# A change to a kernel

A Trainium2 kernel in raw Bass for eight cores. Each change is traced through the code before it is run; then its result is given, and at the end why.

## The inputs

From the reference program:

~~~python
kernel_name = 'mk_recurrent_d1_jaxref_2048_f9881f'
def setup_inputs(seed: int = 0):
    np.random.seed(seed)
    _w = jnp.asarray
    def _L0_attn_setup():
        import jax, jax.numpy as jnp
        import numpy as np
        H = 16
        KVH = 4
        D = 128
        HID = 2048
        EPS = 1e-06
        GROUPS = H // KVH
        def elu_plus_one(x):
            return jax.nn.elu(x) + 1.0
        def _repeat_kv(x, b, s):
            x = x.reshape(b, s, KVH, 1, D)
            x = jnp.broadcast_to(x, (b, s, KVH, GROUPS, D))
            return x.reshape(b, s, H * D)
        def _split_heads(x, b, s, nh):
            return x.reshape(b, s, nh, D).transpose(0, 2, 1, 3)
        key = jax.random.key(seed)
        ks = jax.random.split(key, 8)
        s = 0.02
        return {'hidden_states': jax.random.normal(ks[0], (2, 4096, HID), jnp.float32), 'Wq': jax.random.normal(ks[1], (H * D, HID), jnp.float32) * s, 'bq': jnp.zeros((H * D,), jnp.float32), 'Wk': jax.random.normal(ks[2], (KVH * D, HID), jnp.float32) * s, 'bk': jnp.zeros((KVH * D,), jnp.float32), 'Wv': jax.random.normal(ks[3], (KVH * D, HID), jnp.float32) * s, 'bv': jnp.zeros((KVH * D,), jnp.float32), 'Wo': jax.random.normal(ks[4], (HID, H * D), jnp.float32) * s}
    _L0_attn_in = _L0_attn_setup()
    def _L0_ffn_setup():
        import jax, jax.numpy as jnp
        import numpy as np
        @jax.custom_vjp
        def ste_sign(x):
            return jnp.sign(x)
        def _ste_fwd(x):
            return (jnp.sign(x), None)
        def _ste_bwd(_, g):
            return (g,)
        ste_sign.defvjp(_ste_fwd, _ste_bwd)
        D_MODEL = 2048
        D_HIDDEN = 8192
        key = jax.random.key(seed)
        k_x, k_up, k_dn = jax.random.split(key, 3)
        x = jax.random.normal(k_x, (2, 2048, D_MODEL), dtype=jnp.float32)
        up_weight = jax.random.normal(k_up, (D_HIDDEN, D_MODEL), dtype=jnp.float32) * 0.02
        down_weight = jax.random.normal(k_dn, (D_MODEL, D_HIDDEN), dtype=jnp.float32) * 0.02
        up_scale = jnp.ones((D_HIDDEN,), dtype=jnp.float32)
        down_scale = jnp.ones((D_MODEL,), dtype=jnp.float32)
        output_scale = jnp.ones((1,), dtype=jnp.float32)
        return {'x': x, 'up_weight': up_weight, 'down_weight': down_weight, 'up_scale': up_scale, 'down_scale': down_scale, 'output_scale': output_scale}
    _L0_ffn_in = _L0_ffn_setup()
    _d = {
        "L0_attn_hidden_states": _L0_attn_in["hidden_states"],
        "L0_attn_Wq": _L0_attn_in["Wq"],
        "L0_attn_bq": _L0_attn_in["bq"],
        "L0_attn_Wk": _L0_attn_in["Wk"],
        "L0_attn_bk": _L0_attn_in["bk"],
        "L0_attn_Wv": _L0_attn_in["Wv"],
        "L0_attn_bv": _L0_attn_in["bv"],
        "L0_attn_Wo": _L0_attn_in["Wo"],
        "L0_ffn_up_weight": _L0_ffn_in["up_weight"],
        "L0_ffn_down_weight": _L0_ffn_in["down_weight"],
        "L0_ffn_up_scale": _L0_ffn_in["up_scale"],
        "L0_ffn_down_scale": _L0_ffn_in["down_scale"],
        "L0_ffn_output_scale": _L0_ffn_in["output_scale"],
    }
    _x0 = _d["L0_attn_hidden_states"]
    _d["L0_attn_hidden_states"] = jax.random.normal(jax.random.fold_in(jax.random.key(seed), 1), (4, 4096, 2048), dtype=_x0.dtype)
    del _x0
    return _d
~~~

## The kernel

This version passes the check below. Parts that the changes do not touch are left out, as marked.

~~~python
import numpy as np
from contextlib import ExitStack
import concourse.bass as bass
import concourse.mybir as mybir
from concourse.bass_utils import run_bass_kernel_spmd
F32 = mybir.dt.float32
BF16 = mybir.dt.bfloat16
FP8 = mybir.dt.float8e4
AF = mybir.ActivationFunctionType
ALU = mybir.AluOpType
B, S, DM, H, KVH, DH = 4, 4096, 2048, 16, 4, 8192
KD = KVH * 128
# ... lines 13 to 15 left out
T = S // 2
NSUB = S // 128
NOWN = T // 128
NG = DM // 512
KB = 1024
NQ = H // 2
# ... lines 22 to 28 stand in the diff
W1 = dict(p1="a11", p2="a12", p3="s4", p4="a22", p5="s1", p6="s2", p7="s3")
X1 = dict(p1="b11", p2="b21", p3="b22", p4="t4", p5="t1", p6="t2", p7="t3")
# ... lines 31 to 43 stand in the diff
def build():
    nc = bass.Bass("TRN2", target_bir_lowering=False)
# ... lines 46 to 50 left out
    wo_pre = ext("wo_pre", [4, 128, 8 * 1024])
    up_pre = ext("up_pre", [HC, 128, DM])
    dn_pre = ext("dn_pre", [NJ, 128, 4 * 1024])
# ... lines 54 to 62 left out
    aS = ext("aS", [14, 128, 8 * 512], "Internal", BF16)
    hS = ext("hS", [4, 14, 128, 8 * 512], "Internal", BF16)
    wS = ext("wS", [4, 7, 128, 8 * 1024], "Internal", FP8)
    sS = ext("sS", [T // 128, NG, 128, 512], "Internal", BF16)
    with ExitStack() as top:
        def sem(name):
            return top.enter_context(nc.semaphore(name))
# ... lines 70 to 88 left out
        r0 = sb("r0", [128, 7 * 16 * KB // 2], BF16)
        r1 = sb("r1", [128, 92 * KB // 2], BF16)
        def part(slab, kb0, nbytes, dt):
            b0 = int(kb0 * KB)
            piece = slab[:, b0 // 2:(b0 + nbytes) // 2]
            return piece if dt == BF16 else piece.bitcast(dt)
# ... lines 95 to 105 left out
        bk_bc = part(r1, 88, 2 * KB, F32)
        bv_bc = part(r1, 90, 2 * KB, F32)
        BUNPOS = dict(a11=0, a12=1, a21=2, s1=2, a22=3, s2=4, s3=5, s4=6)
        def bun(g, name):
# ... lines 110 to 120 stand in the diff
        hst_blocks = part(r1, 59, 4 * KB, BF16)
        hst_sums = part(r1, 63, 8 * KB, BF16)
        a11 = [part(r1, 71, 2 * KB, BF16), part(r1, 89, 2 * KB, BF16)]
        c_s1 = part(r1, 73, 4 * KB, F32)
# ... lines 125 to 129 left out
        rec = [part(r1, 38 + 2 * i, 2 * KB, F32) for i in range(2)]
        e_q = part(r1, 85, 4 * KB, F32)
        hr = [part(r1, k, 8 * KB, BF16) for k in (28, 0, 42, 14)]
        acc1 = ([part(r0, 96 + 2 * i, 2 * KB, F32) for i in range(8)] +
# ... lines 134 to 140 stand in the diff
        s_ld = [part(r0, 56 + i, KB, BF16) for i in range(4)]
        t_g = ([part(r0, 80 + 2 * i, 2 * KB, F32) for i in range(4)] +
               [part(r1, 81 + 2 * i, 2 * KB, F32) for i in range(4)])
        x_ld = [part(r0, 88 + 2 * i, 2 * KB, F32) for i in range(4)]
        with ExitStack() as pa:
            ps_tr = [pa.enter_context(nc.psum_tensor(f"ps_tr{i}", [128, DM], BF16))
                     for i in range(2)]
            ps_k = pa.enter_context(nc.psum_tensor("ps_k", [128, 512], F32))
            ps_v = pa.enter_context(nc.psum_tensor("ps_v", [128, 512], F32))
            ps_kv = pa.enter_context(nc.psum_tensor("ps_kv", [128, KD], F32))
            ps_ks = pa.enter_context(nc.psum_tensor("ps_ks", [128, KVH], F32))
        PA = top.enter_context(nc.psum_tensor("psA", [128, 1024], F32))
        PB = top.enter_context(nc.psum_tensor("psB", [128, 1024], F32))
# ... lines 154 to 156 left out
        CHAIN = dict(p1=PA, p2=PA, p6=PB, p7=PB, p4=PB, p5=PC, p3=PC)
        BK = [PA[:, 0:512], PA[:, 512:1024], PB[:, 0:512], PB[:, 512:1024],
# ... lines 159 to 171 left out
        xn_s = sem("xn_s")
# ... lines 173 to 188 left out
        p_s = {p: sem(f"{p}_s") for p in PROD1}
# ... lines 190 to 204 left out
        rel_s = sem("rel_s")
        hsum_s = sem("hsum_s")
        a11_out = [sem(f"a11_out{i}") for i in range(2)]
        blk_out = sem("blk_out")
        sum_out = sem("sum_out")
        j_in = sem("j_in")
        jsg_s = sem("jsg_s")
        jt_s = sem("jt_s")
        j_out = sem("j_out")
        wo_in = [sem(f"wo_in{i}") for i in range(4)]
        wot_s = sem("wot_s")
        h_in = [sem(f"h_in{i}") for i in range(4)]
        hused_s = sem("hused_s")
        wd_in = [sem(f"wd_in{i}") for i in range(8)]
        wused_s = sem("wused_s")
        mm2_s = sem("mm2_s")
# ... lines 221 to 227 stand in the diff
        t1_s = sem("t1_s")
        tmul_s = sem("tmul_s")
# ... lines 230 to 232 left out
        y_out = [sem(f"y_out{i}") for i in range(8)]
        def xn_dst(st):
            if st < NOWN:
                half = r0[:, (st // 8) * 16384:(st // 8 + 1) * 16384]
# ... lines 237 to 241 left out
            tile = [a11[g % 2], hst("a22"), hst("a12"), hst("a21")][r // 2]
            return tile[:, (r % 2) * 512:(r % 2 + 1) * 512]
# ... lines 244 to 258 stand in the diff
                if st == 0:
                    e.wait_ge(ident_s, 2)
                if st >= 2:
                    e.wait_ge(fm_s, st - 1)
                for dc in range(DC):
                    mm = e.transpose(ps_tr[st % 2][:, dc * 128:(dc + 1) * 128],
                                     xn_tm[st % 3][:, dc * 128:(dc + 1) * 128], ident[:])
                mm.then_inc(tr_s, 1)
            def kv_sum(st):
# ... lines 268 to 272 left out
                for kh in range(KVH):
                    first = st == 0 and kh == 0
                    final = st == NSUB - 1 and kh == KVH - 1
                    cols = slice(kh * 128, (kh + 1) * 128)
# ... lines 277 to 386 left out
            def bank_free(stage, pi, tq, b):
                k = group(stage, pi, tq)
                if k == 0:
                    if b == 0:
                        e.wait_ge(rel_s, 4 * (NU - 1) + 1)
                        e.wait_ge(attn_s, 8 * NQ)
                    elif b == 2:
                        e.wait_ge(c21_s, NPAIR)
                    elif b == 4:
                        e.wait_ge(c12_s, NPAIR)
# ... lines 397 to 413 stand in the diff
                            e.wait_ge(wo_in[WOPOS[p]], 64)
                        else:
                            e.wait_ge(wot_s, dict(p5=4, p6=8, p7=12, p4=16)[p])
                    return wo_b[WOPOS[p]]
                i = pi * 4 + kt
                if tq == 0:
                    e.wait_ge(wd_in[i % 8], 16 * (i // 8 + 1))
                return wd[i % 8]
            def bank_product(b, h, w, first, final):
                tt, piece = b // 2, b % 2
                for c in range(8):
                    mm = e.matmul(
                        BK[b],
                        hr[h % 4][:, c * 512 + tt * 128:c * 512 + (tt + 1) * 128],
                        w[:, c * 1024 + piece * 512:c * 1024 + (piece + 1) * 512],
                        start=(first and c == 0), stop=(final and c == 7))
                return mm
            for stage in range(2):
                n_kt = KT[stage]
                for k in range(14):
# ... lines 434 to 447 stand in the diff
                        e.wait_ge(h_in[h % 4], 16 * (h // 4 + 1))
                        w = second_operand(stage, pi, tq, kt)
                        for b in range(8):
                            if kt == 0:
                                bank_free(stage, pi, tq, b)
                            mm = bank_product(b, h, w, kt == 0, kt == n_kt - 1)
                            if kt == n_kt - 1:
                                mm.then_inc(mm2_s, 1)
                            elif b == 7:
                                mm.then_inc(hused_s, 1)
        def vector_program(e):
# ... lines 459 to 482 left out
            def x_sum(k):
                quarter, which = k // 4, k % 4
                cols = slice(quarter * 2048, (quarter + 1) * 2048)
                def q(name):
                    return x_block(name)[:, cols]
                if k == 0:
                    e.wait_ge(vps_s, NOWN)
# ... lines 490 to 495 stand in the diff
                    op = e.tensor_tensor(q("t1"), q("b12"), q("b11"), ALU.subtract)
                elif which == 2:
                    op = e.tensor_tensor(q("t2"), q("b22"), q("t1"), ALU.subtract)
                else:
                    op = e.tensor_tensor(q("t4"), q("b21"), q("t2"), ALU.subtract)
# ... lines 501 to 609 left out
            def attn_mult(g, r):
                n = 8 * g + r
                e.wait_ge(rec_s, n + 1)
                e.wait_ge(pm_s, n + 1)
                if r == 0 and g >= 2:
                    e.wait_ge(a11_out[g % 2], 16 * (g // 2))
                if r == 2 and g >= 1:
                    e.wait_ge(blk_out, 16 * g)
                    e.wait_ge(hsum_s, 4 * g)
                e.tensor_tensor(attn_dst(n), PM[:, :], rec[n % 2], ALU.mult).then_inc(attn_s, 1)
            w_sums(0)
            for g in range(NPAIR):
# ... lines 622 to 640 left out
                if old is not None:
                    attn_mult(old, 4)
# ... lines 643 to 652 stand in the diff
                    h_sums_first(old)
                if NQ < g < NPAIR - 1:
# ... lines 655 to 669 left out
            def wo_sum(k):
                which, cols = k // 4, slice(k % 4 * 2048, (k % 4 + 1) * 2048)
                b11, b21, b12, b22, t2, t1 = [w[:, cols] for w in wo_b]
                if which == 0:
                    if k == 0:
                        e.wait_ge(wo_in[0], 64)
                        e.wait_ge(wo_in[2], 64)
                    op = e.tensor_tensor(t1, b12, b11, ALU.subtract)
                elif which == 1:
                    if k == 4:
                        e.wait_ge(wo_in[3], 64)
                    e.wait_ge(wot_s, k - 3)
                    op = e.tensor_tensor(t2, b22, t1, ALU.subtract)
                elif which == 2:
                    op = e.tensor_tensor(b12, b22, b12, ALU.subtract)
                else:
                    if k == 12:
                        e.wait_ge(mm2_s, 8 * group(0, 2, 0))
                    e.wait_ge(wot_s, k - 7)
                    op = e.tensor_tensor(b21, b21, t2, ALU.subtract)
                op.then_inc(wot_s, 1)
            def finish(n):
                k, t = n % 4, t_g[n % 8]
# ... lines 693 to 768 stand in the diff
                e.wait_ge(aggr, st + 1)
                if st >= 4:
# ... lines 771 to 773 left out
                e.activation(rstd[sl][:], lnv[sl][:], AF.Exp, scale=-0.5).then_inc(rstd_s, 1)
            def ln_apply(st):
                e.wait_ge(negmr_s, st + 1)
                if st >= 3:
# ... lines 778 to 783 stand in the diff
            e.dma_start(bk_bc, bk_d[0:1, :].broadcast_to([128, KD])).then_inc(smalls_in, 16)
            e.dma_start(bv_bc, bv_d[0:1, :].broadcast_to([128, KD])).then_inc(smalls_in, 16)
# ... lines 786 to 790 left out
            for st in range(NSUB):
                if st + 3 < NSUB:
                    ln_rstd(st + 3)
                e.wait_ge(kneg_s, st + 1)
# ... lines 795 to 800 stand in the diff
                    e.wait_ge(sk_s, NSUB)
                elif g <= NQ:
                    e.wait_ge(sq_s, 4 * (g - 1) + 3)
                else:
                    e.wait_ge(rel_s, 4 * (g - 1 - NQ) + 3)
                e.copy(c_s1, PA[:, :]).then_inc(s1_s, 1)
            def copy_c11(g):
                e.wait_ge(p_s["p2"], g + 1)
# ... lines 809 to 822 left out
            def recip(g, r):
# ... lines 824 to 829 left out
                e.activation(rec[n % 2], rec[n % 2], AF.Exp, scale=-1.0).then_inc(rec_s, 1)
            def sign_w(g, half):
                if half == 0:
# ... lines 833 to 846 stand in the diff
                    e.wait_ge(p_s["p2"], g + 1)
                    e.wait_ge(a11_out[g % 2], 16 * (g // 2))
                    e.wait_ge(hsum_s, 4 * (g - 1))
                    op = e.activation(a11[g % 2], PA[:, :], AF.Relu, scale=usc[:, f:f + 1])
                else:
# ... lines 852 to 855 left out
                    op = e.activation(hst(["a11", "a22", "a12", "a21"][k]), CQ[k], AF.Relu,
                                      scale=usc[:, f:f + 1])
                op.then_inc(rel_s, 1)
            for g in range(NPAIR):
                old = g - 1 if 1 <= g <= NQ else None
# ... lines 861 to 871 left out
                if old is not None:
                    recip(old, 7)
                if NQ <= g + 1 < NPAIR:
                    sign_w(g + 1, 0)
                if g >= NQ:
# ... lines 877 to 884 stand in the diff
                    exp_q(g, 1)
                    recip(g, 2)
                    exp_q(g, 2)
                else:
                    relu(g, 1)
# ... lines 890 to 896 stand in the diff
                    y_out[n % 8], 16)
            for stage in range(2):
                for tq in range(2):
                    for b in range(8):
                        pos = tq * 8 + b
                        e.wait_ge(mm2_s, 8 * group(stage, 0, tq) + b + 1)
                        if stage == 0:
                            if pos == 8:
                                e.wait_ge(blk_out, 16 * NPAIR)
# ... lines 906 to 912 stand in the diff
                        e.wait_ge(tmul_s, n + 1)
                        e.activation(t_g[n % 8], t_g[n % 8], AF.Silu,
                                     scale=os_bc[:]).then_inc(silu_s, 1)
# ... lines 916 to 919 left out
        def gpsimd_program(e):
            for i in range(4):
                cols = slice(i * 4 * KD, (i + 1) * 4 * KD)
# ... lines 923 to 928 left out
            for i in range(4):
                cols = slice(i * 4 * KD, (i + 1) * 4 * KD)
                e.dma_start(wvb[:, cols], wv_cm[:, cols]).then_inc(wv_in[i], 16)
            def load_w(g):
# ... lines 933 to 940 left out
                else:
                    e.wait_ge(p_s["p3"], g - 1 if g <= NQ + 1 else g - 2)
                for half in range(2):
                    if g < NQ:
                        src = wq_pre[g + half * NQ, :, :]
                    else:
# ... lines 947 to 976 stand in the diff
                if g == NQ:
                    load_w(NQ + 1)
                elif g > NQ and g + 2 < NPAIR:
# ... lines 980 to 1012 stand in the diff
                e.dma_start(s_ld[k], sS[tok, nn, :, :]).then_inc(s_in[k], 16)
                e.dma_start(x_ld[k], x_own[tok * 128:(tok + 1) * 128, cols]).then_inc(xr_in[k], 16)
            def residual(n):
# ... lines 1016 to 1018 left out
                e.tensor_tensor(t, t, x_ld[k], ALU.add).then_inc(yadd_s, 1)
# ... lines 1020 to 1025 left out
        def sync_program(e):
            def x_load(st):
                sl = st % 3
                src = x_own if st < NOWN else x_oth
                rows = (st % NOWN) * 128
                if st >= 3:
# ... lines 1032 to 1037 stand in the diff
            e.wait_ge(wk_in[3], 16)
            x_load(2)
            e.wait_ge(wv_in[1], 16)
            for st in range(NSUB):
                if st == 1:
# ... lines 1043 to 1048 stand in the diff
                else:
                    i = g - NQ
                    dst = hS[i // 8, b0:b0 + nb, :, i % 8 * 512:(i % 8 + 1) * 512]
                return dst.rearrange("b p n -> p b n")
            def a11_store(g):
                if g < NQ:
                    e.wait_ge(attn_s, 8 * g + 2)
                else:
                    e.wait_ge(rel_s, 4 * (g - NQ) + 1)
                e.dma_start(act_view(g, 12, 2), a11[g % 2].rearrange(
                    "p (b n) -> p b n", b=2)).then_inc(a11_out[g % 2], 16)
            def blocks_store(g):
                if g < NQ:
                    e.wait_ge(attn_s, 8 * g + 6)
                else:
                    e.wait_ge(rel_s, 4 * (g - NQ) + 3)
                e.dma_start(act_view(g, 0, 4), hst_blocks.rearrange(
                    "p (b n) -> p b n", b=4)).then_inc(blk_out, 16)
            def sums_store(g):
# ... lines 1068 to 1078 stand in the diff
                    e.wait_ge(sum_out, 16 * NQ)
                    e.wait_ge(a11_out[0], 16 * (NQ // 2))
                    e.wait_ge(a11_out[1], 16 * (NQ // 2))
                    e.wait_ge(p_s["p3"], NPAIR - 2)
                elif h == 1:
                    e.wait_ge(p_s["p3"], NPAIR - 1)
                elif h == 2:
                    e.wait_ge(jsg_s, 2 * NJ)
                elif h == 3:
                    e.wait_ge(p_s["p3"], NPAIR)
                elif h >= 4:
                    k = h - 4
                    if k < NHO:
                        e.wait_ge(mm2_s, 8 * (k + 1))
                    else:
                        k -= NHO
                        full = k // 4
                        if k % 4 == 3:
                            e.wait_ge(mm2_s, 8 * (NHO + full + 1))
                        else:
                            e.wait_ge(hused_s, 3 * full + k % 4 + 1)
                if h == NHO:
                    e.wait_ge(blk_out, 16 * NPAIR)
                    e.wait_ge(sum_out, 16 * NPAIR)
                    e.wait_ge(a11_out[0], 16 * (NPAIR // 2))
# ... lines 1104 to 1129 stand in the diff
                if i == 0:
                    e.wait_ge(j_out, 16 * NJ)
# ... lines 1132 to 1151 stand in the diff
                k = h - NHO
                pi, tq, kt = k // 8, k // 4 % 2, k % 4
                if tq == 0 and pi + 1 < 7:
# ... lines 1155 to 1157 left out
            for k in range(8):
                e.wait_ge(y_out[k], 16 * (NE // 8))
# ... lines 1160 to 1172 left out
    wo_b = Wo.T.reshape(2, 8, 128, 2, 1024).transpose(0, 3, 2, 1, 4).reshape(2, 2, 128, 8 * 1024)
# ... lines 1174 to 1177 left out
        wo_pre=np.ascontiguousarray(
            np.stack([wo_b[0, 0], wo_b[1, 0], wo_b[0, 1], wo_b[1, 1]])),
        up_pre=np.ascontiguousarray(
            up.reshape(HC, 128, DC, 128).transpose(0, 3, 2, 1).reshape(HC, 128, DM)),
        dn_pre=np.ascontiguousarray(np.concatenate(
            [dn_b[0, :, :, 0], dn_b[1, :, :, 0], dn_b[1, :, :, 1], dn_b[0, :, :, 1]], axis=2)),
# ... lines 1184 to 1216 left out
~~~

## The check

Each version is built for the chip and then run in the instruction-level simulator with its race detector on. The run must end, and the outputs must be finite and agree with the reference within bounds. A version can fail by a data race, a semaphore race, a deadlock, NaN or inf, wrong values, a read of memory that it has not written, or a refusal by the build. The simulator fills memory that was never written with NaN and refuses most reads of bytes that still belong to an earlier tile.

## Change 1, to the kernel above

~~~diff
--- before.py
+++ after.py
@@ -22,7 +22,8 @@
 NU = HC // 2
 NPAIR = NQ + NU
 NJ = NU
-J0 = 6
+NKV = 6
+J0 = 9
 SLOT = [g % 2 if g < NQ else (g - NQ) % 3 for g in range(NPAIR)]
 LOADS = [sum(1 for k in range(g + 1) if SLOT[k] == SLOT[g]) for g in range(NPAIR)]
 PROD1 = ["p1", "p6", "p2", "p7", "p5", "p4", "p3"]
@@ -31,13 +32,18 @@
 RPOS = dict(b11=0, b21=1, b12=2, t1=2, b22=3, t2=4, t3=5, t4=6)
 NSLOT = {8: 0, 9: 1, 12: 2, 13: 3, 1: 4, 2: 5, 4: 6, 5: 7}
 MSLOT = {10: 0, 11: 1, 0: 2, 1: 3, 3: 4, 4: 5, 6: 6, 7: 7}
-PROD2 = ["p1", "p2", "p6", "p7", "p5", "p4", "p3"]
+PROD2 = [["p1", "p2", "p3", "p6", "p5", "p7", "p4"],
+         ["p1", "p2", "p6", "p7", "p5", "p4", "p3"]]
 HBLK = dict(p2=0, p4=1, p5=2, p6=3, p7=4, p3=5, p1=6)
 WBLK = dict(p1=0, p2=1, p3=2, p7=3, p5=4, p6=5, p4=6)
 WOPOS = dict(p1=0, p2=1, p3=3, p6=4, p7=2, p5=5, p4=1)
-EMIT = dict(p2=0, p5=1, p4=2, p3=3)
-SUMS = dict(p6=0, p7=1, p5=2)
+EMIT = [dict(p2=0, p5=1, p7=2, p4=3), dict(p2=0, p5=1, p4=2, p3=3)]
+LOWER = [("p7", "p4"), ("p5", "p4")]
+RIGHT = [("p5", "p7"), ("p5", "p3")]
+SUMS = [dict(p3=0, p6=1, p5=2, p7=3), dict(p6=0, p7=1, p5=2)]
 KT = [1, 4]
+LAST = [(b, kt) for b in range(2) for kt in range(3)] + [(0, 3), (1, 3)] + [
+    (b, kt) for b in range(2, 8) for kt in range(4)]
 NHO = 14
 NHD = 56
 NE = 64
@@ -110,11 +116,15 @@
             return part(r1, 14 * SLOT[g] + 2 * BUNPOS[name], 2 * KB, BF16)
         def bun_tile(g, half):
             return part(r1, 14 * SLOT[g] + 4 * half, 4 * KB, BF16)
-        jraw = part(r1, 42, 8 * KB, BF16)
         JFPOS = dict(b11=0, b21=1, b22=2, b12=3, t3=3, t1=4, t2=5, t4=6)
-        jf_all = part(r1, 50, 7 * KB, FP8)
-        def jf(name):
-            return part(r1, 50 + JFPOS[name], KB, FP8)
+        def job_raw(k, half):
+            slab, kb0 = (r0, 64 + 8 * (k % 2)) if k < NKV else (r1, 42)
+            return part(slab, kb0 + 4 * half, 4 * KB, BF16)
+        def job_sign(k, kb0, n):
+            slab, base = (r0, 96 + 8 * (k % 2)) if k < NKV else (r1, 50)
+            return part(slab, base + kb0, n * KB, FP8)
+        def jf(k, name):
+            return job_sign(k, JFPOS[name], 1)
         HPOS = dict(a21=0, a12=1, a22=2, s1=3, s2=4, s3=5, s4=6)
         def hst(name):
             return part(r1, 57 + 2 * HPOS[name], 2 * KB, BF16)
@@ -134,7 +144,7 @@
                 [part(r1, 57 + 2 * i, 2 * KB, F32) for i in range(8)])
         acc3 = [part(r1, k, 2 * KB, F32)
                 for k in (8, 10, 12, 22, 24, 26, 36, 38, 40, 50, 52, 54, 73, 75, 77, 79)]
-        s_st = [part(r1, 85 + i, KB, BF16) for i in range(4)]
+        s_st = [part(r1, 81 + i, KB, BF16) for i in range(8)]
         wo_b = [part(r0, 16 * i, 16 * KB, BF16) for i in range(6)]
         wd = [part(r0, k, 8 * KB, FP8) for k in (0, 8, 16, 24, 32, 40, 64, 72)]
         dsb = part(r0, 48, 8 * KB, F32)
@@ -221,7 +231,7 @@
         eva_s = sem("eva_s")
         evd_s = sem("evd_s")
         se_s = sem("se_s")
-        s_out = [sem(f"s_out{i}") for i in range(4)]
+        s_out = [sem(f"s_out{i}") for i in range(8)]
         dsb_in = sem("dsb_in")
         s_in = [sem(f"s_in{i}") for i in range(4)]
         xr_in = [sem(f"xr_in{i}") for i in range(4)]
@@ -244,15 +254,18 @@
         def attn_head(n):
             g, r = n // 8, n % 8
             return g + NQ if r // 2 in (1, 2) else g
+        def job_of(g):
+            return g - J0 + NKV if J0 <= g < J0 + NJ - NKV else None
         def group(stage, pi, tq):
             return stage * 14 + pi * 2 + tq
         def sums_before(stage, p, tq):
-            return ((stage * 3 + SUMS[p]) * 2 + tq) * 8
-        def emission(p, pos):
+            return ((stage * len(SUMS[0]) + SUMS[stage][p]) * 2 + tq) * 8
+        def emission(stage, n):
+            p = [q for q in EMIT[stage] if EMIT[stage][q] == n // 16][0]
+            pos = n % 16
             tq, tt, piece = pos // 8, pos % 8 // 2, pos % 2
-            tok = tq * 4 + tt + (8 if p in ("p5", "p4") else 0)
-            n = piece + (2 if p in ("p5", "p3") else 0)
-            return tok, n
+            tok = tq * 4 + tt + (8 if p in LOWER[stage] else 0)
+            return tok, piece + (2 if p in RIGHT[stage] else 0)
         def tensor_program(e):
             def transposes(st):
                 e.wait_ge(xn_s, st + 1)
@@ -397,17 +410,17 @@
                     return
                 before = k - 1
                 bs, bp, bt = before // 14, before % 14 // 2, before % 2
-                name = PROD2[bp]
+                name = PROD2[bs][bp]
                 if name == "p1":
                     e.wait_ge(eva_s, (bs * 2 + bt) * 8 + b + 1)
-                elif name in SUMS:
+                elif name in SUMS[bs]:
                     e.wait_ge(evd_s, sums_before(bs, name, bt) + b + 1)
                 elif bs == 0:
-                    e.wait_ge(se_s, EMIT[name] * 16 + bt * 8 + b + 1)
-                else:
-                    e.wait_ge(t1_s, EMIT[name] * 16 + bt * 8 + b + 1)
+                    e.wait_ge(se_s, EMIT[0][name] * 16 + bt * 8 + b + 1)
+                else:
+                    e.wait_ge(t1_s, EMIT[1][name] * 16 + bt * 8 + b + 1)
             def second_operand(stage, pi, tq, kt):
-                p = PROD2[pi]
+                p = PROD2[stage][pi]
                 if stage == 0:
                     if tq == 0:
                         if p in ("p1", "p2", "p3"):
@@ -434,14 +447,15 @@
                     pi, tq = k // 2, k % 2
                     h0 = k * n_kt + stage * NHO
                     if stage == 1 and k == 13:
-                        for b in range(8):
-                            bank_free(stage, pi, tq, b)
-                            for kt in range(n_kt):
-                                if b == 0:
-                                    e.wait_ge(h_in[(h0 + kt) % 4], 16 * ((h0 + kt) // 4 + 1))
-                                w = second_operand(stage, pi, tq, kt)
-                                mm = bank_product(b, h0 + kt, w, kt == 0, kt == n_kt - 1)
-                            mm.then_inc(mm2_s, 1)
+                        for b, kt in LAST:
+                            if kt == 0:
+                                bank_free(stage, pi, tq, b)
+                            if b == 0:
+                                e.wait_ge(h_in[(h0 + kt) % 4], 16 * ((h0 + kt) // 4 + 1))
+                            w = second_operand(stage, pi, tq, kt)
+                            mm = bank_product(b, h0 + kt, w, kt == 0, kt == n_kt - 1)
+                            if kt == n_kt - 1:
+                                mm.then_inc(mm2_s, 1)
                         continue
                     for kt in range(n_kt):
                         h = h0 + kt
@@ -490,6 +504,10 @@
                     e.wait_ge(fm_s, NOWN)
                 else:
                     e.wait_ge(xs_s, k)
+                if k == 2:
+                    e.wait_ge(jsg_s, 2 * NKV)
+                elif k == 3:
+                    e.wait_ge(j_out, 16 * NKV)
                 if which == 0:
                     op = e.tensor_tensor(q("t3"), q("b22"), q("b12"), ALU.subtract)
                 elif which == 1:
@@ -643,10 +661,10 @@
                     attn_mult(old, 5)
                 if g < NQ - 1:
                     w_sums(g + 1)
+                if old is not None:
+                    attn_mult(old, 6)
                 if g < NQ:
                     sq(g, 0)
-                if old is not None:
-                    attn_mult(old, 6)
                 u3(g)
                 if old is not None:
                     attn_mult(old, 7)
@@ -693,76 +711,96 @@
                 e.wait_ge(silu_s, n + 1)
                 e.wait_ge(s_in[k], 16 * (n // 4 + 1))
                 e.tensor_tensor(t, t, s_ld[k], ALU.mult).then_inc(gs_s, 1)
-            def emit(stage, p, pos, bank, acc):
-                n = EMIT[p] * 16 + pos
-                k = n % 4
-                if stage == 0:
-                    if n >= 4:
-                        e.wait_ge(s_out[k], 16 * (n // 4))
-                    e.tensor_tensor(s_st[k], bank, acc, ALU.add).then_inc(se_s, 1)
-                else:
-                    if n == 0:
-                        for i in range(4):
-                            e.wait_ge(s_out[i], 16 * (NE // 4))
-                    if n >= 8:
-                        e.wait_ge(y_out[n % 8], 16 * (n // 8))
-                    e.tensor_tensor(t_g[n % 8], bank, acc, ALU.add).then_inc(t1_s, 1)
+            def emit_s(p, pos, bank, acc):
+                n = EMIT[0][p] * 16 + pos
+                k = n % 8
+                if n >= 8:
+                    e.wait_ge(s_out[k], 16 * (n // 8))
+                e.tensor_tensor(s_st[k], bank, acc, ALU.add).then_inc(se_s, 1)
+            def emit_t(p, pos, bank, acc):
+                n = EMIT[1][p] * 16 + pos
+                if n == 0:
+                    for i in range(8):
+                        e.wait_ge(s_out[i], 16 * (NE // 8))
+                if n >= 8:
+                    e.wait_ge(y_out[n % 8], 16 * (n // 8))
+                e.tensor_tensor(t_g[n % 8], bank, acc, ALU.add).then_inc(t1_s, 1)
             def scale(p, pos):
-                n = EMIT[p] * 16 + pos
-                tok, nn = emission(p, pos)
+                n = EMIT[1][p] * 16 + pos
+                tok, nn = emission(1, n)
                 if n == 0:
                     e.wait_ge(dsb_in, 16)
                 e.wait_ge(t1_s, n + 1)
                 e.tensor_tensor(t_g[n % 8], t_g[n % 8], dsb[:, nn * 512:(nn + 1) * 512],
                                 ALU.mult).then_inc(tmul_s, 1)
-            for stage in range(2):
-                for pi, p in enumerate(PROD2):
-                    for tq in range(2):
-                        if p == "p1":
-                            continue
-                        for b in range(8):
-                            pos = tq * 8 + b
-                            done = 8 * group(stage, pi, tq) + b + 1
-                            e.wait_ge(mm2_s, done)
-                            bank = BK[b]
-                            if p == "p2":
-                                e.wait_ge(eva_s, stage * 16 + pos + 1)
-                                if stage == 0 and pos == 0:
-                                    e.wait_ge(a11_out[0], 16 * (NPAIR // 2))
-                                    e.wait_ge(a11_out[1], 16 * (NPAIR // 2))
-                                emit(stage, p, pos, bank, acc1[pos])
-                            elif p == "p6":
-                                e.tensor_tensor(acc1[pos], bank, acc1[pos],
-                                                ALU.add).then_inc(evd_s, 1)
-                            elif p == "p7":
-                                if stage == 0 and pos == 0:
-                                    e.wait_ge(rel_s, 4 * NU)
-                                    e.wait_ge(j_out, 16 * NJ)
-                                e.tensor_tensor(acc3[pos], bank, acc1[pos],
-                                                ALU.add).then_inc(evd_s, 1)
-                            elif p == "p5":
-                                emit(stage, p, pos, bank, acc3[pos])
-                                e.tensor_tensor(acc1[pos], bank, acc1[pos],
-                                                ALU.add).then_inc(evd_s, 1)
-                            elif p == "p4":
-                                emit(stage, p, pos, bank, acc3[pos])
-                            else:
-                                emit(stage, p, pos, bank, acc1[pos])
-                            if stage == 0:
-                                if p == "p2" and tq == 0 and b >= 4:
-                                    wo_sum(b - 4)
-                                elif p == "p2" and tq == 1 and 2 <= b < 6:
-                                    wo_sum(b + 2)
-                                elif p == "p6" and tq == 0 and b >= 4:
-                                    wo_sum(4 + b)
-                                elif p == "p6" and tq == 1 and b >= 4:
-                                    wo_sum(8 + b)
-                            elif p in EMIT:
-                                scale(p, pos)
-                                if pos >= 1:
-                                    finish(EMIT[p] * 16 + pos - 1)
-                    if stage == 1 and p in EMIT:
-                        finish(EMIT[p] * 16 + 15)
+            for pi, p in enumerate(PROD2[0]):
+                for pos in range(16):
+                    if p == "p1":
+                        continue
+                    tq, b = pos // 8, pos % 8
+                    bank = BK[b]
+                    e.wait_ge(mm2_s, 8 * group(0, pi, tq) + b + 1)
+                    if p == "p2":
+                        e.wait_ge(eva_s, pos + 1)
+                        if pos == 0:
+                            e.wait_ge(rel_s, 4 * NU)
+                            e.wait_ge(a11_out[0], 16 * (NPAIR // 2))
+                            e.wait_ge(a11_out[1], 16 * (NPAIR // 2))
+                        emit_s(p, pos, bank, acc1[pos])
+                    elif p == "p3":
+                        if pos == 0:
+                            e.wait_ge(j_out, 16 * NJ)
+                        e.tensor_tensor(acc3[pos], bank, acc1[pos], ALU.add).then_inc(evd_s, 1)
+                    elif p == "p6":
+                        e.wait_ge(evd_s, sums_before(0, "p3", 0) + pos + 1)
+                        e.tensor_tensor(acc3[pos], bank, acc3[pos], ALU.add)
+                        e.tensor_tensor(acc1[pos], bank, acc1[pos], ALU.add).then_inc(evd_s, 1)
+                    elif p == "p5":
+                        e.wait_ge(evd_s, sums_before(0, "p6", 0) + pos + 1)
+                        emit_s(p, pos, bank, acc3[pos])
+                        e.wait_ge(se_s, EMIT[0]["p5"] * 16 + pos + 1)
+                        e.tensor_tensor(acc3[pos], bank, acc1[pos], ALU.add).then_inc(evd_s, 1)
+                    elif p == "p7":
+                        e.wait_ge(evd_s, sums_before(0, "p5", 0) + pos + 1)
+                        emit_s(p, pos, bank, acc3[pos])
+                        e.tensor_tensor(acc1[pos], bank, acc1[pos], ALU.add).then_inc(evd_s, 1)
+                    else:
+                        e.wait_ge(evd_s, sums_before(0, "p7", 0) + pos + 1)
+                        emit_s(p, pos, bank, acc1[pos])
+                    if b >= 4:
+                        if p == "p2" and tq == 1:
+                            wo_sum(b - 4)
+                        elif p == "p3":
+                            wo_sum(4 * tq + b)
+                        elif p == "p6" and tq == 0:
+                            wo_sum(8 + b)
+            for pi, p in enumerate(PROD2[1]):
+                for pos in range(16):
+                    if p == "p1":
+                        continue
+                    tq, b = pos // 8, pos % 8
+                    bank = BK[b]
+                    e.wait_ge(mm2_s, 8 * group(1, pi, tq) + b + 1)
+                    if p == "p2":
+                        e.wait_ge(eva_s, 16 + pos + 1)
+                        emit_t(p, pos, bank, acc1[pos])
+                    elif p == "p6":
+                        e.tensor_tensor(acc1[pos], bank, acc1[pos], ALU.add).then_inc(evd_s, 1)
+                    elif p == "p7":
+                        e.tensor_tensor(acc3[pos], bank, acc1[pos], ALU.add).then_inc(evd_s, 1)
+                    elif p == "p5":
+                        emit_t(p, pos, bank, acc3[pos])
+                        e.tensor_tensor(acc1[pos], bank, acc1[pos], ALU.add).then_inc(evd_s, 1)
+                    elif p == "p4":
+                        emit_t(p, pos, bank, acc3[pos])
+                    else:
+                        emit_t(p, pos, bank, acc1[pos])
+                    if p in EMIT[1]:
+                        scale(p, pos)
+                        if pos >= 1:
+                            finish(EMIT[1][p] * 16 + pos - 1)
+                if p in EMIT[1]:
+                    finish(EMIT[1][p] * 16 + 15)
         def scalar_program(e):
             def ln_rstd(st):
                 sl = st % 4
@@ -778,6 +816,13 @@
                     e.wait_ge(tr_s, st - 2)
                 e.activation(xn_tm[st % 3], x_t[st % 3], AF.Identity,
                              scale=rstd[st % 4][:], bias=negmr[st % 4][:]).then_inc(xn_s, 1)
+            def sign_job(k, half):
+                if half == 0:
+                    e.wait_ge(j_in, 32 * (k + 1))
+                    if k >= 1:
+                        e.wait_ge(j_out, 16 * (k - 1 if k < NKV else k))
+                e.activation(job_sign(k, 2 * half, 2), job_raw(k, half), AF.Sign,
+                             saturate=False).then_inc(jsg_s, 1)
             e.dma_start(bq_t[:], bq_d[:, :]).then_inc(smalls_in, 16)
             e.dma_start(usc[:], us_d[:, :]).then_inc(smalls_in, 16)
             e.dma_start(os_bc[:], os_d[0:1, :].broadcast_to([128, 1])).then_inc(smalls_in, 16)
@@ -795,6 +840,8 @@
                 e.activation(ke[st % 2], ke[st % 2], AF.Exp).then_inc(ke_s, 1)
                 if st + 3 < NSUB:
                     ln_apply(st + 3)
+                if 2 <= st < 2 + 2 * NKV:
+                    sign_job((st - 2) // 2, st % 2)
             def copy_s1(g):
                 e.wait_ge(p_s["p1"], g + 1)
                 if g == 0:
@@ -833,14 +880,6 @@
                     e.wait_ge(w_in[SLOT[g]], 32 * LOADS[g])
                 tile = bun_tile(g, half)
                 e.sign(tile, tile).then_inc(sgn_s, 1)
-            def sign_job(k):
-                e.wait_ge(j_in, 32 * (k + 1))
-                if k >= 1:
-                    e.wait_ge(j_out, 16 * k)
-                for half in range(2):
-                    e.activation(part(r1, 50 + 2 * half, 2 * KB, FP8),
-                                 jraw[:, half * 2048:(half + 1) * 2048], AF.Sign,
-                                 saturate=False).then_inc(jsg_s, 1)
             def relu(g, k):
                 f = g - NQ + (NU if k in (1, 2) else 0)
                 if k == 0:
@@ -877,8 +916,9 @@
                     relu(g, 0)
                 if NQ <= g + 1 < NPAIR:
                     sign_w(g + 1, 1)
-                if J0 + 1 <= g <= J0 + NJ:
-                    sign_job(g - 1 - J0)
+                if job_of(g - 1) is not None:
+                    sign_job(job_of(g - 1), 0)
+                    sign_job(job_of(g - 1), 1)
                 if g < NQ:
                     recip(g, 0)
                     recip(g, 1)
@@ -890,7 +930,7 @@
                     relu(g, 2)
                     relu(g, 3)
             def y_store(n):
-                tok, nn = emission([q for q in EMIT if EMIT[q] == n // 16][0], n % 16)
+                tok, nn = emission(1, n)
                 cols = slice(nn * 512, (nn + 1) * 512)
                 e.wait_ge(yadd_s, n + 1)
                 e.dma_start(y_d[tok * 128:(tok + 1) * 128, cols], t_g[n % 8]).then_inc(
@@ -906,7 +946,7 @@
                                 e.wait_ge(sum_out, 16 * NPAIR)
                                 e.wait_ge(a11_out[0], 16 * (NPAIR // 2))
                         else:
-                            e.wait_ge(se_s, EMIT["p3"] * 16 + pos + 1)
+                            e.wait_ge(se_s, EMIT[0]["p4"] * 16 + pos + 1)
                         e.copy(acc1[pos], BK[b]).then_inc(eva_s, 1)
                 if stage == 1:
                     for n in range(NE):
@@ -947,30 +987,33 @@
                         src = up_pre[g - NQ + half * NU, :, :]
                     e.dma_start(bun_tile(g, half), src).then_inc(w_in[SLOT[g]], 16)
             def load_job(k):
-                if k == 0:
+                if k < NKV:
+                    e.wait_ge(xn_s, 3 + 2 * k)
+                    if k >= 2:
+                        e.wait_ge(jsg_s, 2 * (k - 1))
+                elif k == NKV:
                     e.wait_ge(vps_s, NSUB)
                 else:
                     e.wait_ge(jsg_s, 2 * k)
                 for half in range(2):
                     cols = slice(half * 2048, (half + 1) * 2048)
-                    e.dma_start(jraw[:, cols], dn_pre[k, :, cols]).then_inc(j_in, 16)
+                    e.dma_start(job_raw(k, half), dn_pre[k, :, cols]).then_inc(j_in, 16)
             def job_sum(k, i):
                 if i == 0:
                     e.wait_ge(jsg_s, 2 * (k + 1))
-                    op = e.tensor_tensor(jf("t1"), jf("b12"), jf("b11"), ALU.subtract,
-                                         saturate=False)
                 else:
                     e.wait_ge(jt_s, 4 * k + i)
-                    if i == 1:
-                        op = e.tensor_tensor(jf("t2"), jf("b22"), jf("t1"), ALU.subtract,
-                                         saturate=False)
-                    elif i == 2:
-                        op = e.tensor_tensor(jf("t4"), jf("b21"), jf("t2"), ALU.subtract,
-                                         saturate=False)
-                    else:
-                        op = e.tensor_tensor(jf("t3"), jf("b22"), jf("b12"), ALU.subtract,
-                                         saturate=False)
-                op.then_inc(jt_s, 1)
+                out, one, two = [("t1", "b12", "b11"), ("t2", "b22", "t1"),
+                                 ("t4", "b21", "t2"), ("t3", "b22", "b12")][i]
+                e.tensor_tensor(jf(k, out), jf(k, one), jf(k, two), ALU.subtract,
+                                saturate=False).then_inc(jt_s, 1)
+            for k in range(NKV):
+                load_job(k)
+                if k >= 1:
+                    for i in range(4):
+                        job_sum(k - 1, i)
+            for i in range(4):
+                job_sum(NKV - 1, i)
             load_w(0)
             load_w(1)
             for g in range(NPAIR):
@@ -980,33 +1023,30 @@
                     load_w(g + 2)
                 elif 1 <= g < NQ:
                     load_w(g + 1)
-                if J0 + 2 <= g <= J0 + NJ + 1:
-                    job_sum(g - 2 - J0, 3)
-                if J0 <= g < J0 + NJ:
-                    load_job(g - J0)
-                if J0 + 1 <= g <= J0 + NJ:
-                    job_sum(g - 1 - J0, 0)
-                    job_sum(g - 1 - J0, 1)
-                    job_sum(g - 1 - J0, 2)
+                if job_of(g - 2) is not None:
+                    job_sum(job_of(g - 2), 3)
+                if job_of(g) is not None:
+                    load_job(job_of(g))
+                if job_of(g - 1) is not None:
+                    for i in range(3):
+                        job_sum(job_of(g - 1), i)
                 if g == NQ:
                     load_w(NQ + 2)
-            for i, blk in enumerate((0, 1, 2, 3)):
-                if i == 0:
-                    e.wait_ge(p_s["p1"], NPAIR)
-                elif i == 1:
-                    e.wait_ge(p_s["p3"], NPAIR)
-                else:
-                    e.wait_ge(mm2_s, 8 * (i - 1))
+            for blk in (0, 1, 3, 2):
+                if blk == 2:
+                    e.wait_ge(mm2_s, 8)
+                else:
+                    e.wait_ge(p_s[{0: "p1", 1: "p2", 3: "p3"}[blk]], NPAIR)
                 for k in range(4):
                     cols = slice(k * 2048, (k + 1) * 2048)
-                    e.dma_start(wo_b[blk][:, cols], wo_pre[i, :, cols]).then_inc(wo_in[i], 16)
+                    e.dma_start(wo_b[blk][:, cols], wo_pre[blk, :, cols]).then_inc(wo_in[blk], 16)
             e.wait_ge(mm2_s, 8 * NHO)
             e.dma_start(dsb, ds_d[0:1, :].broadcast_to([128, DM])).then_inc(dsb_in, 16)
-            for k in range(4):
-                e.wait_ge(s_out[k], 16 * (NE // 4))
+            for k in range(8):
+                e.wait_ge(s_out[k], 16 * (NE // 8))
             def gate_loads(n):
                 k = n % 4
-                tok, nn = emission([q for q in EMIT if EMIT[q] == n // 16][0], n % 16)
+                tok, nn = emission(1, n)
                 cols = slice(nn * 512, (nn + 1) * 512)
                 if n >= 4:
                     e.wait_ge(yadd_s, n - 3)
@@ -1032,6 +1072,11 @@
                     e.wait_ge(xn_s, st - 2)
                     e.wait_ge(aggr, st - 2)
                 e.dma_start(x_t[sl], src[rows:rows + 128, :]).then_inc(x_in[sl], 16)
+            def job_store(k):
+                e.wait_ge(jt_s, 4 * (k + 1))
+                dst = wS[k // 8, :, :, k % 8 * 1024:(k % 8 + 1) * 1024]
+                e.dma_start(dst.rearrange("b p n -> p b n"), job_sign(k, 0, 7).rearrange(
+                    "p (b n) -> p b n", b=7)).then_inc(j_out, 16)
             x_load(0)
             e.wait_ge(wk_in[1], 16)
             x_load(1)
@@ -1043,6 +1088,8 @@
                     e.wait_ge(wv_in[3], 16)
                 if st + 3 < NSUB:
                     x_load(st + 3)
+                if 9 <= st < 9 + 2 * NKV and st % 2:
+                    job_store((st - 9) // 2)
             def act_view(g, b0, nb):
                 if g < NQ:
                     dst = aS[b0:b0 + nb, :, g * 512:(g + 1) * 512]
@@ -1068,11 +1115,6 @@
                 e.wait_ge(hsum_s, 4 * (g + 1))
                 e.dma_start(act_view(g, 4, 8), hst_sums.rearrange(
                     "p (b n) -> p b n", b=8)).then_inc(sum_out, 16)
-            def job_store(k):
-                e.wait_ge(jt_s, 4 * (k + 1))
-                dst = wS[k // 8, :, :, k % 8 * 1024:(k % 8 + 1) * 1024]
-                e.dma_start(dst.rearrange("b p n -> p b n"), jf_all.rearrange(
-                    "p (b n) -> p b n", b=7)).then_inc(j_out, 16)
             def h_load(h):
                 if h == 0:
                     e.wait_ge(blk_out, 16 * NQ)
@@ -1104,26 +1146,26 @@
                     e.wait_ge(a11_out[1], 16 * (NPAIR // 2))
                 if h < NHO:
                     pi, tq = h // 2, h % 2
-                    src = aS[HBLK[PROD2[pi]] * 2 + tq, :, :]
+                    src = aS[HBLK[PROD2[0][pi]] * 2 + tq, :, :]
                 else:
                     k = h - NHO
                     pi, tq, kt = k // 8, k // 4 % 2, k % 4
-                    src = hS[kt, HBLK[PROD2[pi]] * 2 + tq, :, :]
+                    src = hS[kt, HBLK[PROD2[1][pi]] * 2 + tq, :, :]
                 e.dma_start(hr[h % 4], src).then_inc(h_in[h % 4], 16)
             for g in range(NPAIR):
-                if J0 + 2 <= g <= J0 + NJ + 1:
-                    job_store(g - 2 - J0)
+                if job_of(g - 2) is not None:
+                    job_store(job_of(g - 2))
                 if g >= 1:
                     blocks_store(g - 1)
+                    if g == NPAIR - 1:
+                        h_load(1)
                     sums_store(g - 1)
-                if g == NPAIR - 1:
+                a11_store(g)
+                if g == NPAIR - 2:
                     h_load(0)
-                a11_store(g)
-                if g == NPAIR - 1:
-                    h_load(1)
+                    h_load(2)
             blocks_store(NPAIR - 1)
             sums_store(NPAIR - 1)
-            h_load(2)
             h_load(3)
             def wd_load(i):
                 pi, kt = i // 4, i % 4
@@ -1132,20 +1174,19 @@
                     e.wait_ge(mm2_s, 8 * group(0, 6, 0))
                 if pi >= 2:
                     e.wait_ge(mm2_s, 8 * group(1, pi - 1, 0))
-                e.dma_start(wd[i % 8], wS[kt, WBLK[PROD2[pi]], :, :]).then_inc(wd_in[i % 8], 16)
+                e.dma_start(wd[i % 8], wS[kt, WBLK[PROD2[1][pi]], :, :]).then_inc(wd_in[i % 8], 16)
             def s_store(n):
-                p = [q for q in EMIT if EMIT[q] == n // 16][0]
-                tok, nn = emission(p, n % 16)
+                tok, nn = emission(0, n)
                 e.wait_ge(se_s, n + 1)
-                e.dma_start(sS[tok, nn, :, :], s_st[n % 4]).then_inc(s_out[n % 4], 16)
-            for pi, p in enumerate(PROD2):
+                e.dma_start(sS[tok, nn, :, :], s_st[n % 8]).then_inc(s_out[n % 8], 16)
+            for pi, p in enumerate(PROD2[0]):
                 for tq in range(2):
                     h = pi * 2 + tq
-                    if p in EMIT:
+                    if p in EMIT[0]:
                         for b in range(8):
-                            s_store(EMIT[p] * 16 + tq * 8 + b)
+                            s_store(EMIT[0][p] * 16 + tq * 8 + b)
                     h_load(h + 4)
-                if p == "p4":
+                if p == "p7":
                     for i in range(4):
                         wd_load(i)
             for h in range(NHO, NHO + NHD):
~~~

### Trace

1. Hunks in order.
- Constants: NKV=6, J0=9; per-stage PROD2, EMIT, SUMS, LOWER, RIGHT; LAST.
- Jobs below NKV get two raw buffers (r0 64..80 KiB) and two sign buffers (r0 96..112 KiB).
- s_st has 8 slots from r1 81; s_out has 8 semaphores.
- emission and sums_before take the stage into account. bank_free and second_operand index by stage.
- The last matmul group is issued in the order LAST.
- x_sum gains waits on jsg_s and j_out. attn_mult(old, 6) moves ahead of sq(g, 0).
- Vector stage loops are rewritten.
- sign_job runs in the scalar `st` loop, load_job and job_sum at the head of gpsimd, job_store in the sync `st` loop.
- The Wo load order and the first h_load positions change.

2. Job numbering. NQ=8; the signs wait for 2*NJ and one job covers one pair, so NU=NJ=32 (DH/128/2) and NPAIR=40. job_of(9)=6, job_of(34)=31, job_of(35)=None. Jobs 0..5 plus 6..31 make 32. The last store is at g=36, below 40. The numbering is complete.

3. Stage 0 arithmetic. acc1=p1. At p3 acc3=p1+p3. At p6 both gain p6. At p5 acc3+p5 = p1+p3+p5+p6 is emitted, which is the upper right sum of stage 1 (p1+p6+p5+p3). Then acc3=p1+p6+p5. At p7 that plus p7 is emitted, lower right, and acc1=p1+p6+p7. At p4 it gains p4, lower left. LOWER[0]=(p7,p4) and RIGHT[0]=(p5,p7) agree. Values hold.

4. Counts of stage 0. sums_before(1, ...) starts at 1*4*16=64; stage 0 increments evd_s for p3, p6, p5, p7, 16 each, so 64. Read after write on the Vector engine: p6 waits for p3's evd_s, p5 for p6's, p7 for p5's, p4 for p7's. The overwrite of acc3 in p5 waits for se_s. The copy into acc1 in stage 1 waits `EMIT[0]["p4"] * 16 + pos + 1`, the last reader. These agree.

5. Wo sums. In p2's second half wo_sum 0..3 run; in p3 4*tq+b gives 4..7 then 8..11; in p6 12..15. k=12 overwrites wo_b[1], which p2 reads, and waits mm2_s 8*group(0,2,0)=32, the end of p2. p6 needs wot_s 8, p5 4, p7 12, p4 16, all produced in earlier or concurrent products with no backward wait. Blocks 0, 1, 3 are loaded after p1, p2, p3 of the last pair, the users of b11, b21, b22 in X1. No fault.

6. LAST. Banks 0 and 1 take kt 0..2 each, then (0,3), (1,3), then 2..7 in full. Each bank begins with kt=0 and increments mm2_s at kt=3, in order 0..7. The open groups lie in different banks, and the page on PSUM puts the clearing by a first matmul at one bank. h_in is waited for at b=0 before each kt is used by b=1. Fine.

7. h_load moves. hr[0] at r1 28 is in slot 2, last used by g=37 (29%3=2), and h=0 waits p3 at 38. hr[1] at r1 0 is in slot 0, last used by g=38, and h=1 waits 39. h=2 at r1 42 waits jsg_s 64, whose last sign stands at g=35. They close on those lines.

8. Sign buffers in the new phase. sign_job(k,0) overwrites buffer k%2 and waits `j_out` 16*(k-1), stores 0..k-2. Can this hang? It stands at st=2+2k, after ln_apply(5+2k), so xn_s reaches 6+2k. Store k-2 stands at sync st=5+2k, behind x_load(8+2k), which waits xn_s 6+2k. It is met exactly. For k=5: st=12, xn_s 16, store 3 at st=15 behind x_load(18), which waits 16. No cycle. Can store k-1 mix into the same wait? It stands behind x_load(10+2k), needing xn_s 8+2k, which scalar issues at st=4+2k, past the wait. So j_out is clean.

9. The same question for j_in, which is still one semaphore. load_job(k) issues two DMAs, each `.then_inc(j_in, 16)`, and sign_job(k,0) waits `j_in` 32*(k+1). Before, load_job(k) waited jsg_s 2*k, so only one job was in flight. Now the gate is `xn_s, 3 + 2 * k` and, for k>=2, `jsg_s, 2 * (k - 1)`.
- k=0: gpsimd issues load 0 at xn_s 3. There is no job_sum at k=0. Load 1 follows at xn_s 5, with no jsg_s wait.
- xn_s 5 comes from ln_apply(4), issued by scalar at st=1. sign_job(0,0) with its wait `j_in >= 32` stands at st=2, after ln_apply(5). So load 1 may be in flight before scalar has passed that wait.

10. Does anything make load 0 land before load 1 starts? gpsimd waits only on xn_s between them, and xn_s does not depend on j_in until scalar passes st=2. Both loads go out on one queue, but the Trainium skill's page on DMA says that issue order is no completion order and names this case: two DMAs in flight on one semaphore let an early wait pass on the later one's increments. Here early engine completions of load 1 can help make up the 32 while part of load 0 is still arriving.

11. A middle trip, k=3. load_job(3) waits xn_s 9 (ln_apply(8), scalar st=5) and jsg_s 4 (signs of jobs 0 and 1). sign_job(2,0), waiting j_in 96, stands at st=6. The job_sum(1) in between waits jsg_s 4 only. Job 3's increments can again meet job 2's wait. The last, k=5: xn_s 13 is issued at st=9, and sign_job(4,0) waits 160 at st=10. The overlap holds on every early trip. From job 6 on the gate is vps_s 32 or jsg_s 2*k, so one job at a time.

12. Consequence on memory: after a mixed wait, `e.activation(job_sign(...), job_raw(k, half), AF.Sign)` may read bytes that the DMA still writes. That is a data race behind the same cause; the semaphore is the first unordered thing. Several other streams of this kernel with DMAs in flight hold a semaphore per slot (x_in, h_in, s_out, a11_out).

13. The remaining places. x_sum writes t2 (r0 64..80) from k=2 and t4 (96..112) from k=3, after jsg_s 12 and j_out 96, so the job buffers are finished. Who else holds r0 64..112 in the first phase is in left-out lines. The swap of attn_mult(old, 6) and sq depends on left-out tensor lines. s_st at r1 81..89 is guarded by `rel_s, 4 * NU` in p2; the tenants of 81..85 are partly unseen.

14. Weighing. The arithmetic, the counters and the j_out chain hold. The j_in wait in the first phase can be met by increments of two different jobs, on every schedule that the waits allow, for k=0..4. The forecast is a semaphore race on j_in, with the data race on the raw buffer as its second face. The doubt is whether the detector treats DMAs of one queue as ordered.

Verdict before the run: it fails with a semaphore race (chance of passing: 12 in 100).

### Result

The version failed with a semaphore race.

~~~text
SemaphoreRace: Activation (I-15523) waits for semaphore $167 j_in >= 32, which can be met by Pool (I-17308) (incremented it to 16), Pool (I-17309) (incremented it to 32) and also by Pool (I-17311) (incremented it to 48), Pool (I-17312) (incremented it to 64): on hardware the wait may pass after either.
~~~

## Trying a fix

Steps 9 and 10 found this: Activation's wait `j_in >= 32` belongs to job 0; Pool I-17308 and I-17309 are its halves, I-17311 and I-17312 job 1's. Each buffer needs its own count. Separately, `wd_load(2)` and `wd_load(3)` overwrite `wo_b[1]`, which p4, now last, still reads.

~~~diff
--- before.py
+++ after.py
@@ -218,5 +218,5 @@
         blk_out = sem("blk_out")
         sum_out = sem("sum_out")
-        j_in = sem("j_in")
+        j_in = [sem(f"j_in{i}") for i in range(2)]
         jsg_s = sem("jsg_s")
         jt_s = sem("jt_s")
@@ -819,5 +819,5 @@
             def sign_job(k, half):
                 if half == 0:
-                    e.wait_ge(j_in, 32 * (k + 1))
+                    e.wait_ge(j_in[k % 2], 32 * (k // 2 + 1))
                     if k >= 1:
                         e.wait_ge(j_out, 16 * (k - 1 if k < NKV else k))
@@ -998,5 +998,5 @@
                 for half in range(2):
                     cols = slice(half * 2048, (half + 1) * 2048)
-                    e.dma_start(job_raw(k, half), dn_pre[k, :, cols]).then_inc(j_in, 16)
+                    e.dma_start(job_raw(k, half), dn_pre[k, :, cols]).then_inc(j_in[k % 2], 16)
             def job_sum(k, i):
                 if i == 0:
@@ -1187,7 +1187,7 @@
                             s_store(EMIT[0][p] * 16 + tq * 8 + b)
                     h_load(h + 4)
-                if p == "p7":
-                    for i in range(4):
-                        wd_load(i)
+                if p in ("p7", "p4"):
+                    for i in range(2):
+                        wd_load(i + (2 if p == "p4" else 0))
             for h in range(NHO, NHO + NHD):
                 k = h - NHO
~~~

Load k waits for the signs of job k-2 before raising the same semaphore, so each wait sees only its own job's increments. Jobs from 6 on keep a stricter gate. The later `wd` loads stand behind `h_load(17)`, which waits for `mm2_s` 112, the end of p4. One semaphore is added. The remaining risk is a tenant of r0 64 to 80 or 96 to 112 KiB, or a hidden wait that `x_sum` closes into a cycle. Chance of passing: 72 in 100.

The patched version passed the check.

The run confirms the cure for `j_in`; the patched version was not run on a chip. "each wait sees only its own job's increments" is false: from job 2 on, 32 * (k // 2 + 1) also counts earlier jobs of that parity. For job 6, `job_sum(5, 0)`'s `jsg_s` 12 supplies the order. No message named the `wo_b[1]` overlap and no run tested its hunk alone. That hunk gives up the early start of `wd_load(2)` and `wd_load(3)`.

## Why change 1 failed

Before the change `e.wait_ge(jsg_s, 2 * k)` protected the single `j_in`: job 1 loaded only after job 0 was signed.

A chip could be harmed too (not run): the deciding rule, from the Trainium skill's DMA page, is one semaphore per in-flight slot, since a later DMA's early engine completions can fill the count. The sign could then read raw bytes still arriving.

The trace in hindsight. The forecast was right, and steps 9 and 10 decided it. One slip, in step 11: "The job_sum(1) in between waits jsg_s 4 only". Its sums 1 to 3 also wait `jt_s`, 5 to 7 for k = 1. Those are met by Pool's own earlier sums, so the overlap stands. Step 14's "on every schedule that the waits allow" says too much: where a job's wait passes before the next load is issued, nothing mixes. The waits only leave the mixing open.

The result settles the doubt about DMAs of one queue: here the detector does not take their completion increments as ordered. Step 8's finding that `j_out` is clean recounts, and the patched version passed with `j_out` left as one semaphore. The data race of step 12 has the same cause.

The trace passed over a place in the printed lines. Step 5 checks the blocks of Wo only against their own loads and sums. The new order puts p4 last in stage 0, on `wo_b[1]` at r0 16 to 32 KiB, where `wd[2]` and `wd[3]` lie. `wd_load` waited for `mm2_s` only up to 96, the end of p7. Before the change the last product was p3, on `wo_b[3]`, clear of every `wd` tile. No run reported this. Step 13 leaves places to left-out lines.

To carry over. When a change lets a second load start before the first is consumed, check whether the two share one completion semaphore and whether anything keeps the later increments behind the earlier wait, or behind the increments which that wait counts. If nothing does, and the earlier wait counts only part of the increments in flight, restore such an order or give each slot in flight its own semaphore. When it reorders the readers of a buffer, recount every wait that stood for the last of them.
